# A change to a kernel

A Trainium2 kernel in raw Bass. Each change is traced through the code before it is run; then its result is given, and at the end why.

## The inputs

The reference program's inputs, by name, type and shape:

~~~text
x: float32 [12500, 128]
src: int32 [212500]
dst: int32 [212500]
edge_weight: float32 [212500]
L0_gnn_W1: float32 [128, 64]
L0_gnn_a_src1: float32 [64]
L0_gnn_a_dst1: float32 [64]
L0_gnn_b1: float32 [64]
L0_gnn_W2: float32 [64, 128]
L0_gnn_a_src2: float32 [128]
L0_gnn_a_dst2: float32 [128]
L0_gnn_b2: float32 [128]
L1_gnn_Wq: float32 [128, 128]
L1_gnn_bq: float32 [128]
L1_gnn_Wk: float32 [128, 128]
L1_gnn_bk: float32 [128]
L1_gnn_Wv: float32 [128, 128]
L1_gnn_bv: float32 [128]
L1_gnn_Wskip: float32 [128, 128]
L1_gnn_bskip: float32 [128]
L1_gnn_Wo: float32 [128, 128]
L1_gnn_bo: float32 [128]
L1_gnn_g1: float32 [128]
L1_gnn_b1: float32 [128]
L1_gnn_Wf1: float32 [128, 512]
L1_gnn_bf1: float32 [512]
L1_gnn_Wf2: float32 [512, 128]
L1_gnn_bf2: float32 [128]
L1_gnn_g2: float32 [128]
L1_gnn_b2: float32 [128]
L2_gnn_Wm: float32 [257, 128]
L2_gnn_bm: float32 [128]
L2_gnn_W1: float32 [256, 128]
L2_gnn_b1: float32 [128]
L2_gnn_W2: float32 [128, 128]
L2_gnn_b2: float32 [128]
~~~

## The kernel

This version passes the check below. Parts that the changes do not touch are left out, as marked.

~~~python
import concourse.bass as bass
from concourse import mybir
from contextlib import ExitStack
P = 128
G = 16
GE = G * P
SLOTS = 3
RING = 6
QUAD = 4
QUADS = G // QUAD
NT = 125
BANK = 512
BIG = 1e30
C_IN = 128
HID = 64
ROW1 = HID + 2
HEADS = 8
HD = C_IN // HEADS
# ... lines 19 to 38 left out
    where, at = {}, 0
# ... lines 40 to 43 left out
def build(nc, t, out):
    fp32, i32 = mybir.dt.float32, mybir.dt.int32
    ALU, ACT, AX = mybir.AluOpType, mybir.ActivationFunctionType, mybir.AxisListType
    DVE_ONLY, SP_ONLY = (mybir.EngineType.DVE,), (mybir.EngineType.SP,)
    ds = bass.ds
    N = t["x"].shape[0]
    E = t["src"].shape[0]
    NCH, NG = chunk_counts(E)
    EP = NCH * P
    NW = N + P
    assert NG >= 2 * SLOTS
    _, CONST = constants()
# ... lines 56 to 77 left out
    def sbuf(ctx, name, shape, dt=fp32):
        return ctx.enter_context(nc.sbuf_tensor(f"{name}_{ctx.number}", list(shape), dt))
    def psum(ctx, name, shape):
        return ctx.enter_context(nc.psum_tensor(f"{name}_{ctx.number}", list(shape), fp32))
    def sem(ctx, name):
        ctx.semaphores.append(nc.alloc_semaphore(f"{name}_{ctx.number}"))
        return ctx.semaphores[-1]
    def wait(eng, semaphore, value):
        if not isinstance(value, int) or value > 0:
            eng.wait_ge(semaphore, value)
# ... lines 88 to 92 left out
    def spread(ap, *dims):
        return bass.AP(ap.tensor, ap.offset, [list(ap.ap[0]), *[list(d) for d in dims]])
    def over_partitions(ap, n):
        return bass.AP(ap.tensor, ap.offset, [[0, n], *[list(d) for d in ap.ap]])
    def groups_loop(eng, body):
        for g in range(NG):
            body(g, g % SLOTS)
# ... lines 100 to 121 left out
        def link(self, instruction, apart=False):
            self.note(instruction)
            self.settle(apart)
    def uses(g, slot):
        return g // SLOTS if isinstance(g, int) else (g - slot) // SLOTS
# ... lines 127 to 144 left out
    acc = sbuf(whole, "acc", [P, 2, NW])
    src_idx = sbuf(whole, "src_idx", [P, NCH], i32)
    def const(name, rows=P, cols=None):
        at, n = CONST[name]
        return consts[0:rows, at:at + (cols or n)]
    ident, iota, ones = const("ident"), const("iota"), const("ones")
# ... lines 151 to 211 left out
    def prepare_and_first():
# ... lines 213 to 216 left out
        UNITS = [(group, part) for group in range(len(GROUPS)) for part in range(3)]
# ... lines 218 to 469 left out
    def nodes_second():
        TURNS = N // TURN
        with Phase() as ctx:
# ... lines 473 to 486 left out
            weights_in, bias_in, w_turned, w_T_copied, to_scores_made, weights_ready, ones_set = (
                sem(ctx, n) for n in ("weights_in", "bias_in", "w_turned", "w_T_copied", "to_scores_made", "weights_ready", "ones_set"))
            stored = [sem(ctx, f"stored{m}") for m in range(3)]
            turned, den_ready, rden_ready, divided, h_ready, parts_ready, scores_ready, src_ready, dst_turned, dst_copied = (
                sem(ctx, n) for n in ("turned", "den_ready", "rden_ready", "divided", "h_ready", "parts_ready", "scores_ready",
                                      "src_ready", "dst_turned", "dst_copied"))
# ... lines 493 to 496 left out
                def _(sp):
                    sp.dma_start(w[:], t["L0_gnn_W2"]).then_inc(weights_in, 16)
                    sp.dma_start(a[:, 0:1], t["L0_gnn_a_src2"].rearrange("(k a) -> k a", a=1)).then_inc(weights_in, 16)
                    sp.dma_start(a[:, 1:2], t["L0_gnn_a_dst2"].rearrange("(k a) -> k a", a=1)).then_inc(weights_in, 16)
                    sp.dma_start(bias[:], over_partitions(t["L0_gnn_b1"], NT)).then_inc(bias_in, 16)
                    sp.wait_ge(ones_set, 1)
                    for n in range(TURNS):
                        sp.wait_ge(src_ready, n + 1)
                        move_rows(sp, turn_rows(table1, n), rows[n % 3], stored[n % 3])
                    for m in range(3):
                        sp.wait_ge(stored[m], ROWS_MOVED * len(range(m, TURNS, 3)))
# ... lines 508 to 597 left out
    class Rows:
# ... lines 599 to 624 left out
        def act_scale(self, act, n, to, rows, kind=ACT.Identity):
            act.wait_ge(self.shift_ready, n + 1)
            for s in range(WIDE):
                last = nc.scalar.activation(to[:, s, :], rows[:, s, :], kind,
                                            bias=self.shift[n % 2][:, s:s + 1], scale=self.rstd[n % 2][:, s:s + 1])
            return last
    def nodes_third():
        TURNS = N // TURN
        QKV = 3 * C_IN
        with Phase() as ctx:
            w_gat = sbuf(ctx, "w_gat", [ROW1, C_IN + 1])
            bias = sbuf(ctx, "bias", [NT, C_IN])
# ... lines 637 to 655 left out
            weights_in, gat_in, gat_set, gat_ready, weights_ready = (
# ... lines 657 to 704 left out
                def _(pool):
                    over_tiles = lambda row: spread(row, [0, WIDE], [1, C_IN])
                    def shift_x(n):
                        pool.wait_ge(x_in[n % 3], ROWS_MOVED * (n // 3 + 1))
                        nc.gpsimd.tensor_tensor(x[n % 3][:], x[n % 3][:], over_tiles(bias[:]), ALU.add).then_inc(x_shifted, 1)
                    def add_bias(n):
                        pool.wait_ge(q_copied, n + 1)
                        nc.gpsimd.tensor_tensor(q[n % 2][:], q[n % 2][:], over_tiles(b_qkv[:, 0:C_IN]), ALU.add).then_inc(q_ready, 1)
                    pool.wait_ge(gat_in, 32)
                    shift_x(0)
                    shift_x(1)
                    pool.wait_ge(weights_ready, 1)
                    for n in range(TURNS):
                        if n + 2 < TURNS:
                            shift_x(n + 2)
                        add_bias(n)
# ... lines 721 to 819 left out
    class Softmax:
        def __init__(self, ctx, heads, begun):
            self.heads, self.rows, self.begun = heads, heads * G, begun
            H, R = self.heads, self.rows
# ... lines 824 to 829 left out
            self.last = sbuf(ctx, "last", [R, G])
            self.over_chunks = [sbuf(ctx, f"over_chunks{n}", [H, G + 1]) for n in range(SLOTS)]
            self.before = sbuf(ctx, "before", [R, 1])
            self.before_all = sbuf(ctx, "before_all", [R, G])
            self.expo = sbuf(ctx, "expo", [R, P + 1])
# ... lines 835 to 842 stand in the diff
            else:
                self.pick_chunk, self.pick_head = const("chunk_of_row"), const("head_of_row")
                self.pick_row, self.pick_feature = const("row_of_head", H), const("feature_of_row")
            names = ("score_ready", "turned_ready", "last_ready", "by_head", "running", "by_row",
                     "shifted", "exps_ready", "scales_ready", "by_edge", "weights_ready")
            (self.score_ready, self.turned_ready, self.last_ready, self.by_head, self.running,
             self.by_row, self.shifted, self.exps_ready, self.scales_ready, self.by_edge,
             self.weights_ready) = (sem(ctx, n) for n in names)
# ... lines 851 to 888 left out
        def dve_exponents(self, chain):
            chain.settle()
            nc.vector.tensor_tensor(self.expo[:, 0:P], self.turned[:], self.shift[:], ALU.subtract)
            nc.vector.tensor_scalar(self.expo[:, P:P + 1], self.before[:], self.shift[:, 0:1], 0.0, ALU.subtract, ALU.min).then_inc(self.shifted, 1)
        def dve_shift(self, dve, chain, g, slot):
            self.dve_before(dve, chain, g)
            self.dve_pick_before(chain)
# ... lines 896 to 904 stand in the diff
            nc.tensor.transpose(self.turned[:], self.score[:], ident).then_inc(self.turned_ready, 1)
        def pe_by_head(self, pe, g):
            pe.wait_ge(self.begun, 1)
            pe.wait_ge(self.last_ready, g + 1)
            nc.tensor.matmul(self.small[0:self.heads, 0:G], self.pick_head, self.last[:], start=True, stop=True).then_inc(self.by_head, 1)
        def pe_by_row(self, pe, g, slot):
            pe.wait_ge(self.begun, 1)
            pe.wait_ge(self.running, g + 1)
            nc.tensor.matmul(self.small[0:self.rows, G:2 * G], self.pick_row, self.over_chunks[slot][:, 0:G], start=True, stop=True).then_inc(self.by_row, 1)
        def pe_by_edge(self, pe, g):
# ... lines 915 to 929 stand in the diff
    fills = [0] * RING
    class Gathers:
# ... lines 932 to 950 left out
        _, values = nc.values_load_multi_w_load_instructions(
            base[0:1, ds(c, n)], engines=engines, min_val=0, max_val=N,
            skip_runtime_bounds_check_because="a dst, or N for padding")
        return values
    def edges_gat(first):
        with Phase() as ctx:
            begun = sem(ctx, "begun")
            sm = Softmax(ctx, 1, begun)
            gathers = Gathers([sbuf(ctx, f"rows{n}", [P, G, ROW1]) for n in range(SLOTS)])
            local = sbuf(ctx, "local", [P, NCH])
            copies = sbuf(ctx, "copies", [P, NCH])
            base = sbuf(ctx, "base", [1, NCH], i32)
            weight = [sbuf(ctx, f"weight{n}", [P, G]) for n in range(SLOTS)]
            dst_score = [sbuf(ctx, f"dst_score{n}", [P, G]) for n in range(SLOTS)]
            picked = sbuf(ctx, "picked", [P, 2, P])
            raw_score = sbuf(ctx, "raw_score", [P, G])
            minus = [sbuf(ctx, f"minus{n}", [P, G]) for n in range(SLOTS)]
            hot = [sbuf(ctx, f"hot{j}", [P, QUAD, P]) for j in range(QUADS)]
# ... lines 969 to 975 stand in the diff
            with nc.Block() as block:
                @block.sync
                def _(sp):
                    sp.dma_start(local[:], dst_local).then_inc(fixed_in, 16)
                    sp.dma_start(copies[:], last_local).then_inc(fixed_in, 16)
                    sp.dma_start(base[:], win_base.rearrange("(a c) -> a c", a=1)).then_inc(fixed_in, 16)
                    if first:
                        sp.wait_ge(begun, 1)
                        sp.dma_start(weight_row[0:E], t["edge_weight"]).then_inc(copied, 16)
                        sp.dma_start(weight_row[E:EP].rearrange("(a n) -> a n", a=1), pad_weight[:]).then_inc(copied, 16)
                    def body(g, slot):
                        sm.load(sp, g, slot)
                        if first:
                            ap = chunk_starts(g)
                            by_head = bass.AP(ap.tensor, ap.offset, [list(ap.ap[0]), [0, HEADS], list(ap.ap[1])])
                            sp.dma_start(seg_start[ds(g * G, G), :, :], by_head).then_inc(copied, 16)
                    groups_loop(sp, body)
                    if first:
                        sp.wait_ge(copied, 16 * (2 + NG))
                @block.gpsimd
                def _(pool):
                    gathers.run(pool, summed, QUADS, table1)
                @block.vector
                def _(dve):
# ... lines 1000 to 1015 stand in the diff
                        for q in range(0, G, 4):
                            at = load_bases(base, c0 + q, 4, DVE_ONLY)
                            for k in range(q, q + 4):
                                done[0] += 1
                                pick(c0 + k, k, slot, at[k - q]).then_inc(first, 1)
                                dve.wait_ge(first, done[0])
                    def add(g, slot, k, at):
                        if k % QUAD == 0:
                            dve.wait_ge(summed, g * QUADS + (k // QUAD + 1))
                        wait(dve, added, g * G + k)
# ... lines 1026 to 1028 left out
                    def body(g, slot, scores=True, sums=True):
                        behind = (slot + 1) % SLOTS
                        if scores:
                            chain.turn(g)
                        for k in range(G):
# ... lines 1034 to 1037 left out
                            if scores and sums and not (isinstance(g, int) and g == NG - 1):
                                if k % 4 == 0:
                                    ahead = load_bases(base, g * G + (k + G), 4, DVE_ONLY)
# ... lines 1041 to 1043 left out
                            if scores and k in AFTER:
                                what = AFTER[k]
                                if what == "score":
# ... lines 1047 to 1049 left out
                                    nc.vector.scalar_tensor_tensor(sm.score[:], raw_score[:], SLOPE, raw_score[:], ALU.mult, ALU.max).then_inc(sm.score_ready, 1)
                                elif what == "last":
                                    sm.dve_last(dve, chain, g, slot)
                                elif what == "running":
# ... lines 1054 to 1062 stand in the diff
                                    nc.vector.scalar_tensor_tensor(minus[slot][:], sm.edge_weights(), -1.0, twice, ALU.mult, ALU.mult)
                                    nc.vector.tensor_copy(sm.rescale[slot][:], sm.chunk_scales()).then_inc(sm.weights_ready, 1)
                    pick_first(0, 0)
                    pick_first(G, 1)
                    groups_loop(dve, lambda g, slot: body(g, slot, sums=not (isinstance(g, int) and g == 0)))
                    body(NG, NG % SLOTS, scores=False)
                    at = load_bases(base, NG * G - QUAD, QUAD, DVE_ONLY)
                    for n in range(QUAD):
# ... lines 1071 to 1077 stand in the diff
                            last = nc.scalar.activation(hot[j][:, n, :], iota, ACT.Abs, bias=local[:, ds(g * G + (j * QUAD + n), 1)], scale=-1.0)
                        last.then_inc(distance, 1)
                        act.wait_ge(distance, g * QUADS + (j + 1))
                        if j == 0:
                            act.wait_ge(sm.weights_ready, g + 1)
                        for n in range(QUAD):
                            k = j * QUAD + n
                            last = nc.scalar.activation(hot[j][:, n, :], hot[j][:, n, :], ACT.Relu,
                                                        bias=weight[slot][:, k:k + 1], scale=minus[slot][:, k:k + 1])
                        last.then_inc(hot_ready, 1)
                    def body(g, slot, scores=True, sums=True):
                        for j in range(QUADS):
                            if sums:
                                one_hot(g - 1, (slot - 1) % SLOTS, j)
                            if scores and j == 2:
                                sm.act_exp(act, g)
# ... lines 1094 to 1096 left out
                def _(pe):
                    pe.wait_ge(begun, 1)
                    def body(g, slot, scores=True, sums=True):
                        for k in range(G):
# ... lines 1101 to 1108 left out
                            if scores and k in AFTER:
                                what = AFTER[k]
# ... lines 1111 to 1120 left out
    def edges_transformer():
        PAIR = 2
        PAIRS = G // PAIR
        with Phase() as ctx:
            begun = sem(ctx, "begun")
            sm = Softmax(ctx, HEADS, begun)
# ... lines 1127 to 1133 stand in the diff
            q_win = [sbuf(ctx, f"q_win{n}", [P, QUAD, C_IN]) for n in range(2)]
            hot_T = [sbuf(ctx, f"hot_T{n}", [P, QUAD, P]) for n in range(2)]
            hot_T_ps = psum(ctx, "hot_T_ps", [P, QUAD, P])
            q_edge = psum(ctx, "q_edge", [P, QUAD, C_IN])
            window = psum(ctx, "window", [P, QUAD, PAIR, 2 * P])
            local_in = [sem(ctx, f"local_in{n}") for n in range(SLOTS)]
            q_win_in = [sem(ctx, f"q_win_in{n}") for n in range(2)]
            steps, distance, hot_ready, hot_T_turned, hot_T_ready, q_expanded, multiplied = (
# ... lines 1142 to 1148 stand in the diff
            with nc.Block() as block:
                @block.sync
                def _(sp):
                    def load_base(g):
                        wait(sp, added, (g - BASES + 1) * G)
# ... lines 1154 to 1157 left out
                    def load_group(g, slot):
                        wait(sp, hot_ready, (g - SLOTS + 1) * QUADS)
# ... lines 1160 to 1168 left out
                    def body(g, slot):
                        load_group(g, slot)
                        if g + 2 < NG:
                            load_base(g + 2)
                        if not isinstance(g, int) or g >= 1:
                            load_q(g - 1, 1)
                            load_q(g - 1, 2)
                            load_q(g - 1, 3)
                        load_q(g, 0)
# ... lines 1178 to 1181 left out
                def _(pool):
                    gathers.run(pool, summed, PAIRS, kv_rows)
                @block.vector
                def _(dve):
# ... lines 1186 to 1189 left out
                    def multiply(g, slot, j):
# ... lines 1191 to 1193 left out
                        nc.vector.tensor_tensor(k_rows, k_rows, q_edge[:], ALU.mult).then_inc(multiplied, 1)
                    def score(g, slot, j):
                        k_rows = gathers.of(g)[:, j * QUAD:(j + 1) * QUAD, 0:C_IN]
                        dve.wait_ge(multiplied, g * QUADS + (j + 1))
                        out_ = sm.score[:, j * QUAD * HEADS:(j + 1) * QUAD * HEADS]
                        last = nc.vector.tensor_reduce(
                            out_.rearrange("e (c h) -> e c h", h=HEADS),
                            k_rows.rearrange("e c (h d) -> e c h d", d=HD), axis=AX.X, op=ALU.add)
                        if j == QUADS - 1:
                            last.then_inc(sm.score_ready, 1)
                    def add(g, slot, j, n, at):
                        k = j * QUAD + n
                        if k % PAIR == 0:
                            dve.wait_ge(summed, g * PAIRS + (k // PAIR + 1))
                        wait(dve, added, g * G + k)
                        win = acc[:, :, ds(at[n], P)]
                        nc.vector.scalar_tensor_tensor(
                            win, win, sm.rescale[slot][:, k:k + 1],
                            window[:, k // PAIR % QUAD, k % PAIR, :].rearrange("f (a n) -> f a n", a=2),
# ... lines 1213 to 1220 stand in the diff
                            chain.turn(g)
                        for j in range(QUADS):
                            ahead, adding = quad(g, slot, j + 2), quad(g - 1, before, j - 1)
                            chained = there(g) and j == QUADS - 1
# ... lines 1225 to 1236 left out
                            if chained:
                                sm.dve_shifts(chain, slot)
                            if there(adding[0]):
                                add(*adding, 1, at)
                            if chained:
                                sm.dve_exponents(chain)
# ... lines 1243 to 1257 stand in the diff
                                sm.dve_last(dve, chain, g, slot)
                            elif there(g) and j == 2:
# ... lines 1260 to 1267 left out
                def _(act):
                    def one_hot(g, slot, j):
                        wait(act, summed, (g - SLOTS) * PAIRS + (j + 1) * (QUAD // PAIR))
                        if j == 0:
                            act.wait_ge(local_in[slot], (uses(g, slot) + 1) * 16)
                        quad = slice(j * QUAD, (j + 1) * QUAD)
                        for k in range(j * QUAD, (j + 1) * QUAD):
                            last = nc.scalar.activation(hot[slot][:, k, :], iota, ACT.Abs, bias=local[slot][:, k:k + 1], scale=-1.0)
                        last.then_inc(distance, 1)
                        act.wait_ge(distance, g * QUADS + (j + 1))
                        nc.scalar.activation(hot[slot][:, quad, :], hot[slot][:, quad, :], ACT.Relu, bias=1.0, scale=-1.0).then_inc(hot_ready, 1)
                    def copy_hot_T(g, j):
# ... lines 1280 to 1293 stand in the diff
                    one_hot(0, 0, 3)
                    def body(g, slot):
                        behind = (slot + 1) % SLOTS
                        for j in range(QUADS):
# ... lines 1298 to 1315 stand in the diff
                    def turn_hot(g, slot, j):
                        wait(pe, hot_T_ready, g * QUADS + j)
                        pe.wait_ge(hot_ready, g * QUADS + (j + 1))
# ... lines 1319 to 1326 left out
                            last = nc.tensor.matmul(q_edge[:, k, :], hot_T[j % 2][:, k, :], q_win[j % 2][:, k, :], start=True, stop=True)
                        last.then_inc(q_expanded, 1)
                    def sum_window(g, slot, j, n):
                        k = j * QUAD + n
# ... lines 1331 to 1337 stand in the diff
                        if k % PAIR == PAIR - 1:
                            last.then_inc(summed, 1)
# ... lines 1340 to 1342 left out
                    def body(g, slot):
                        for j in range(QUADS):
# ... lines 1345 to 1351 stand in the diff
                            if there(behind[0]):
# ... lines 1353 to 1358 stand in the diff
                            if there(now[0]):
                                sum_window(*now, 0)
                                sum_window(*now, 1)
# ... lines 1362 to 1367 stand in the diff
                    body(NG + 1, (NG + 1) % SLOTS)
    def nodes_fourth():
# ... lines 1370 to 1651 left out
                            times_w_src(k - 3)
                        if there(k - 1):
                            turn_sum2(k - 1)
# ... lines 1655 to 1662 stand in the diff
            gathers = Gathers([sbuf(ctx, f"rows{n}", [P, G, C_IN]) for n in range(SLOTS)])
            last_at = [sbuf(ctx, f"last_at{n}", [P, G]) for n in range(SLOTS)]
            start = [sbuf(ctx, f"start{n}", [P, GE]) for n in range(SLOTS)]
# ... lines 1666 to 1670 left out
            hot = [sbuf(ctx, f"hot{j}", [P, QUAD, P]) for j in range(QUADS)]
            COLUMNS = 3
            message = [psum(ctx, f"message{n}", [C_IN, QUAD * P]) for n in range(COLUMNS)]
            turned = [psum(ctx, f"turned{n}", [P, QUAD, C_IN]) for n in range(2)]
# ... lines 1675 to 1682 stand in the diff
                    step(*(((at - back) // QUADS, (at - back) // QUADS % SLOTS, (at - back) % QUADS) if 0 <= at - back < NG * QUADS else None
                           for back in range(BACK + 1)))
            with nc.Block() as block:
                @block.sync
                def _(sp):
                    sp.dma_start(base[:], win_base.rearrange("(a c) -> a c", a=1)).then_inc(fixed_in, 16)
                    sp.dma_start(w_edge[:], t["L2_gnn_Wm"][2 * C_IN:2 * C_IN + 1, :]).then_inc(fixed_in, 16)
                    def body(g, slot):
                        load_edges(sp, g, slot, last_at, last_local, local_in, hot_ready)
                        wait(sp, scanned, (g - SLOTS + 1) * QUADS)
                        edges = ds(g * GE, GE)
                        sp.dma_start(start[slot][:], over_partitions(start_row[edges], P)).then_inc(start_in[slot], 16)
                        sp.dma_start(edge_w[slot][:], over_partitions(weight_row[edges], 1)).then_inc(start_in[slot], 16)
                    groups_loop(sp, body)
                @block.gpsimd
                def _(pool):
                    gathers.run(pool, messages, QUADS, zs_rows)
                @block.vector
                def _(dve):
                    nc.vector.memset(run_max[QUADS - 1][:, QUAD * P - 1:QUAD * P], -BIG).then_inc(begun, 1)
                    nc.vector.memset(acc[:, 0, :], 0.0).then_inc(begun, 1)
                    dve.wait_ge(begun, 2)
                    dve.wait_ge(fixed_in, 32)
                    def step(now, one_back, two_back, three_back, four_back, five_back):
                        if now:
                            g, slot, j = now
                            if j == 0:
                                dve.wait_ge(start_in[slot], (uses(g, slot) + 1) * 32)
                            dve.wait_ge(messages, g * QUADS + (j + 1))
                            wait(dve, turned_ready, (g - 1) * QUADS + (j + 1))
                            wait(dve, scanned, g * QUADS + j)
# ... lines 1714 to 1725 stand in the diff
                            dve.wait_ge(summed, g * QUADS + (j + 1))
                            for k in range(QUAD):
                                wait(dve, added, g * G + (j * QUAD + k))
                                win = acc[:, 0, ds(at[k], P)]
                                nc.vector.tensor_tensor(win, win, window[:, (g * QUADS + j) % COLUMNS, k, :], ALU.add).then_inc(added, 1)
                    steps(dve, step)
# ... lines 1732 to 1737 stand in the diff
                            wait(act, summed, g * QUADS + (j - 1))
                            nc.scalar.activation(max_rows[j % 2][:], turned[j % 2][:], ACT.Copy).then_inc(max_ready, 1)
                    steps(act, step)
                @block.tensor
                def _(pe):
                    pe.wait_ge(begun, 1)
# ... lines 1744 to 1773 left out
    def nodes_fifth():
        TURNS = N // TURN
        with Phase() as ctx:
# ... lines 1777 to 1796 left out
            with nc.Block() as block:
# ... lines 1798 to 1834 left out
                def _(pool):
                    pool.wait_ge(bias_in, 48)
                    for n in range(TURNS):
                        pool.wait_ge(x_in[n % 3], ROWS_MOVED * (n // 3 + 1))
                        nc.gpsimd.tensor_tensor(x[n % 3][:], x[n % 3][:], spread(b_2[:], [0, WIDE], [1, C_IN]), ALU.add).then_inc(x_shifted, 1)
# ... lines 1840 to 1867 left out
                def _(act):
# ... lines 1869 to 1874 left out
                    def scale(n):
# ... lines 1876 to 1911 left out
    def edges_mean():
        with Phase() as ctx:
            begun = sem(ctx, "begun")
            gathers = Gathers([sbuf(ctx, f"rows{n}", [P, G, C_IN]) for n in range(SLOTS)])
            local = [sbuf(ctx, f"local{n}", [P, G]) for n in range(SLOTS)]
            base = sbuf(ctx, "base", [1, NCH], i32)
            hot = [sbuf(ctx, f"hot{j}", [P, QUAD, P]) for j in range(QUADS)]
            window = psum(ctx, "window", [C_IN, QUADS, QUAD, P])
# ... lines 1920 to 1931 stand in the diff
                @block.vector
                def _(dve):
                    nc.vector.memset(acc[:, 0, :], 0.0).then_inc(begun, 1)
# ... lines 1935 to 1945 stand in the diff
                        for n in range(QUAD):
                            k = j * QUAD + n
                            win = acc[:, 0, ds(at[n], P)]
                            wait(dve, added, 2 * (g * G + k) - 1)
                            nc.vector.tensor_tensor(win, win, window[:, j, n, :], ALU.add).then_inc(added, 1)
                            win = acc[0:1, 1, ds(at[n], P)]
                            wait(dve, added, 2 * (g * G + k))
                            nc.vector.tensor_tensor(win, win, count[:, j, n, :], ALU.add).then_inc(added, 1)
# ... lines 1954 to 1966 stand in the diff
                    adds(NG - 1, (NG - 1) % SLOTS, QUADS - 2)
                    adds(NG - 1, (NG - 1) % SLOTS, QUADS - 1)
                @block.tensor
                def _(pe):
                    pe.wait_ge(begun, 1)
                    def body(g, slot):
                        for j in range(QUADS):
                            gathers.landed(pe, g, j)
                            pe.wait_ge(hot_ready, g * QUADS + (j + 1))
                            wait(pe, added, 2 * ((g - 1) * G + (j + 1) * QUAD))
                            for n in range(QUAD):
                                nc.tensor.matmul(window[:, j, n, :], gathers.of(g)[:, j * QUAD + n, :], hot[j][:, n, :], start=True, stop=True)
                            nc.tensor.matmul(count[:, j, :, :], ones[:, 0:1], hot[j][:], start=True, stop=True).then_inc(summed, 1)
                    groups_loop(pe, body)
    def nodes_last():
        TURNS = N // TURN
        with Phase() as ctx:
# ... lines 1984 to 1989 left out
            turned, count_ready, rcount_ready, out_ready = (sem(ctx, n) for n in ("turned", "count_ready", "rcount_ready", "out_ready"))
# ... lines 1991 to 1993 left out
                def _(sp):
                    def load_x(n):
                        move_rows(sp, x[n % 4], turn_rows(x3, n), x_in[n % 4])
                    for n in range(4):
                        load_x(n)
                    for n in range(TURNS):
                        sp.wait_ge(out_ready, n + 1)
                        move_rows(sp, turn_rows(out, n), xn[n % 4], stored[n % 4])
                        if n + 4 < TURNS:
                            load_x(n + 4)
                    for m in range(4):
                        sp.wait_ge(stored[m], ROWS_MOVED * len(range(m, TURNS, 4)))
# ... lines 2006 to 2027 left out
                def _(pe):
                    for n in range(TURNS):
                        wait(pe, out_ready, n - 2)
                        for s in range(WIDE):
                            nc.tensor.transpose(sums_ps[n % 3][0:NT, s, :], of_tile(acc[:, 0, cols(n)], s), ident)
                        for s in range(WIDE):
                            last = nc.tensor.matmul(count_ps[n % 3][0:NT, s:s + 1], of_tile(acc[0:1, 1, cols(n)], s), ones[0:1, 0:1], start=True, stop=True)
                        last.then_inc(turned, 1)
# ... lines 2036 to 2061 left out
~~~

## The check

Each version is built for the chip and then run in the instruction-level simulator with its race detector on. The run must end, and the outputs must be finite and agree with the reference within bounds. A version can fail by a data race, a semaphore race, a deadlock, NaN or inf, wrong values, a read of memory that it has not written, or a refusal by the build. The simulator fills memory that was never written with NaN and refuses most reads of bytes that still belong to an earlier tile. The race detector takes semaphore waits and drains, with what follows from them, as order. Queue order serves between TensorE's matmuls and transposes, except in the row-tile case below; on another engine it does not order a compute instruction's write after an earlier compute instruction's read, whatever the distance. It also counts as data races, when nothing orders them, two engines on one PSUM bank and 32-partition quadrant, reads included; two matmuls from different row tiles of one tiling mode into one bank and quadrant; and two Pool instructions in which different Q7 cores both read or both write the same 16 partitions, the cores being counted from each operand's start partition. A wait on an engine's compute instruction covers its earlier compute instructions. Most reads of SBUF or PSUM bytes last written under another tensor's name are refused, padding included.

## Change 1, to the kernel above

~~~diff
--- before.py
+++ after.py
@@ -835,8 +835,9 @@
             self.exps = sbuf(ctx, "exps", [R, P + 1])
             self.scales = sbuf(ctx, "scales", [R, G])
             self.rescale = [sbuf(ctx, f"rescale{n}", [P, G]) for n in range(SLOTS)]
-            self.turned = psum(ctx, "turned", [R, P])
-            self.small = psum(ctx, "small", [P, 3 * G + R])
+            chain_ps = psum(ctx, "chain_ps", [P, BANK])
+            self.turned, self.small = chain_ps[0:R, 0:P], chain_ps[:, P:P + 3 * G]
+            self.by_edge_ps = psum(ctx, "by_edge_ps", [P, BANK])
             if heads == 1:
                 self.pick_chunk, self.pick_head = const("ident", R, G), const("ones", R, 1)
                 self.pick_row, self.pick_feature = const("ones", 1, R), const("ones", R, P)
@@ -896,9 +897,6 @@
             self.dve_maxima(chain, slot)
             self.dve_shifts(chain, slot)
             self.dve_exponents(chain)
-        def dve_scales(self, dve, g):
-            dve.wait_ge(self.exps_ready, g + 1)
-            nc.vector.tensor_scalar(self.scales[:], self.pick_chunk, self.exps[:, P:P + 1], None, ALU.mult).then_inc(self.scales_ready, 1)
         def pe_turn(self, pe, g):
             pe.wait_ge(self.begun, 1)
             pe.wait_ge(self.score_ready, g + 1)
@@ -915,15 +913,17 @@
             R = self.rows
             pe.wait_ge(self.begun, 1)
             pe.wait_ge(self.exps_ready, g + 1)
-            nc.tensor.transpose(self.small[:, 3 * G:3 * G + R], self.exps[:, 0:P], ident[0:R, 0:R])
+            nc.tensor.transpose(self.edge_weights(), self.exps[:, 0:P], ident[0:R, 0:R])
             pe.wait_ge(self.begun, 1)
             pe.wait_ge(self.scales_ready, g + 1)
             nc.tensor.matmul(self.small[:, 2 * G:3 * G], self.pick_feature, self.scales[:], start=True, stop=True).then_inc(self.by_edge, 1)
         def act_exp(self, act, g):
             act.wait_ge(self.shifted, g + 1)
             nc.scalar.activation(self.exps[:], self.expo[:], ACT.Exp).then_inc(self.exps_ready, 1)
+            act.wait_ge(self.exps_ready, g + 1)
+            nc.scalar.activation(self.scales[:], self.pick_chunk, ACT.Identity, scale=self.exps[:, P:P + 1]).then_inc(self.scales_ready, 1)
         def edge_weights(self):
-            return self.small[:, 3 * G:3 * G + self.rows]
+            return self.by_edge_ps[:, 0:self.rows]
         def chunk_scales(self):
             return self.small[:, 2 * G:3 * G]
     rows_in = [[nc.alloc_semaphore(f"rows_in{n}_{j}") for j in range(QUADS)] for n in range(RING)]
@@ -969,7 +969,11 @@
             pad_weight = sbuf(ctx, "pad_weight", [1, EP - E])
             copied = sem(ctx, "copied")
             window = psum(ctx, "window", [P, QUADS, QUAD, P])
+            iota_ps = psum(ctx, "iota_ps", [P, BANK])[:, 0:P]
+            half = sbuf(ctx, "half", [P, 1])
+            half_set = sem(ctx, "half_set")
             fixed_in = sem(ctx, "fixed_in")
+            copies_ready = sem(ctx, "copies_ready")
             first, steps = sem(ctx, "first"), sem(ctx, "steps")
             distance, hot_ready, summed, added = (sem(ctx, n) for n in ("distance", "hot_ready", "summed", "added"))
             AFTER = {1: "score", 3: "last", 5: "running", 7: "shift", 11: "scales", 14: "weights"}
@@ -1000,16 +1004,16 @@
                     chain = Chain(dve, steps)
                     if first:
                         nc.vector.memset(pad_weight[:], 0.0)
+                    nc.vector.memset(half[:], 0.5).then_inc(half_set, 1)
                     sm.dve_begin().then_inc(begun, 1)
                     nc.vector.memset(acc[:, 1, N:NW], 0.0)
                     nc.vector.memset(acc[:, 0, :], 0.0)
                     dve.wait_ge(begun, 1)
                     dve.wait_ge(fixed_in, 48)
-                    nc.vector.tensor_scalar(copies[:], copies[:], 0.0, 1.0, ALU.is_ge, ALU.add).then_inc(begun, 1)
-                    dve.wait_ge(begun, 2)
+                    dve.wait_ge(copies_ready, 2)
                     def pick(c, k, slot, at):
                         return nc.vector.scalar_tensor_tensor(
-                            picked[:, k % 2, :], iota, local[:, ds(c, 1)], acc[:, 1, ds(at, P)],
+                            picked[:, k % 2, :], iota_ps, local[:, ds(c, 1)], acc[:, 1, ds(at, P)],
                             ALU.is_equal, ALU.mult, accum_out=dst_score[slot][:, k:k + 1])
                     done = [0]
                     def pick_first(c0, slot):
@@ -1054,9 +1058,7 @@
                                     sm.dve_running(dve, chain, g, slot)
                                 elif what == "shift":
                                     sm.dve_shift(dve, chain, g, slot)
-                                elif what == "scales":
-                                    sm.dve_scales(dve, g)
-                                else:
+                                elif what == "weights":
                                     dve.wait_ge(sm.by_edge, g + 1)
                                     twice = copies[:, ds(g * G, G)]
                                     nc.vector.tensor_tensor(weight[slot][:], sm.edge_weights(), twice, ALU.mult)
@@ -1071,7 +1073,12 @@
                         add(NG - 1, (NG - 1) % SLOTS, G - QUAD + n, at[n])
                 @block.scalar
                 def _(act):
+                    nc.scalar.activation(iota_ps, iota, ACT.Copy)
+                    act.wait_ge(half_set, 1)
                     act.wait_ge(fixed_in, 48)
+                    nc.scalar.activation(copies[:], copies[:], ACT.Sign, bias=half[:]).then_inc(copies_ready, 1)
+                    act.wait_ge(copies_ready, 1)
+                    nc.scalar.activation(copies[:], copies[:], ACT.Copy, bias=1.5, scale=0.5).then_inc(copies_ready, 1)
                     def one_hot(g, slot, j):
                         wait(act, summed, (g - 1) * QUADS + (j + 1))
                         for n in range(QUAD):
@@ -1127,7 +1134,8 @@
             gathers = Gathers([sbuf(ctx, f"rows{n}", [P, G, 2 * C_IN]) for n in range(SLOTS)])
             hot = [sbuf(ctx, f"hot{n}", [P, G, P]) for n in range(SLOTS)]
             local = [sbuf(ctx, f"local{n}", [P, G]) for n in range(SLOTS)]
-            weight = sbuf(ctx, "weight", [P, G, HD, HEADS])
+            WEIGHTS = 6
+            weight = sbuf(ctx, "weight", [P, WEIGHTS * QUAD, HD, HEADS])
             BASES = 6
             base = sbuf(ctx, "base", [1, BASES * G], i32)
             base_in = [sem(ctx, f"base_in{n}") for n in range(BASES)]
@@ -1142,7 +1150,6 @@
                 sem(ctx, n) for n in ("steps", "distance", "hot_ready", "hot_T_turned", "hot_T_ready",
                                       "q_expanded", "multiplied"))
             v_weighted, summed, added = (sem(ctx, n) for n in ("v_weighted", "summed", "added"))
-            last_weights = sem(ctx, "last_weights")
             there = lambda g: not isinstance(g, int) or 0 <= g < NG
             def quad(g, slot, j):
                 return g + j // QUADS, (slot + j // QUADS) % SLOTS, j % QUADS
@@ -1213,8 +1220,8 @@
                             ALU.mult, ALU.add).then_inc(added, 1)
                     def weigh(g, slot, j):
                         v_rows = gathers.of(g)[:, j * QUAD:(j + 1) * QUAD, C_IN:2 * C_IN].rearrange("e c (d h) -> e c d h", h=HEADS)
-                        w = weight[:, j * QUAD:(j + 1) * QUAD, :, :]
-                        nc.vector.tensor_tensor(v_rows, v_rows, w, ALU.mult).then_inc(v_weighted, 1)
+                        w = sm.edge_weights()[:, j * QUAD * HEADS:(j + 1) * QUAD * HEADS]
+                        nc.vector.tensor_tensor(v_rows, v_rows, spread(w, [HEADS, QUAD], [0, HD], [1, HEADS]), ALU.mult).then_inc(v_weighted, 1)
                     def body(g, slot):
                         before = (slot - 1) % SLOTS
                         if there(g):
@@ -1243,15 +1250,11 @@
                             if there(g - 1):
                                 if j == 0:
                                     dve.wait_ge(sm.weights_ready, g)
-                                elif j == QUADS - 1:
-                                    dve.wait_ge(last_weights, g)
                                 weigh(g - 1, before, j)
                             if there(adding[0]):
                                 add(*adding, 2, at)
                             if there(g) and j == 2:
                                 sm.dve_running(dve, chain, g, slot)
-                            elif chained:
-                                sm.dve_scales(dve, g)
                             if there(adding[0]):
                                 add(*adding, 3, at)
                             if there(g) and j == 1:
@@ -1280,14 +1283,15 @@
                         act.wait_ge(hot_T_turned, g * QUADS + (j + 1))
                         wait(act, q_expanded, g * QUADS + (j - 1))
                         nc.scalar.activation(hot_T[j % 2][:], hot_T_ps[:], ACT.Copy).then_inc(hot_T_ready, 1)
-                    def copy_weights(g, slot, part):
-                        chunks = slice(0, G - QUAD) if part == 0 else slice(G - QUAD, G)
-                        n = chunks.stop - chunks.start
-                        w = sm.edge_weights()[:, chunks.start * HEADS:chunks.stop * HEADS]
-                        return nc.scalar.activation(weight[:, chunks, :, :], spread(w, [HEADS, n], [0, HD], [1, HEADS]), ACT.Copy)
-                    def last_quad_weights(g, slot):
-                        wait(act, summed, g * PAIRS)
-                        copy_weights(g, slot, 1).then_inc(last_weights, 1)
+                    def copy_weights(g):
+                        w = sm.edge_weights()
+                        at, done = g * QUADS % WEIGHTS, 0
+                        while done < QUADS:
+                            n = min(QUADS - done, WEIGHTS - at)
+                            last = nc.scalar.activation(weight[:, at * QUAD:(at + n) * QUAD, :, :], spread(w[:, done * QUAD * HEADS:(done + n) * QUAD * HEADS],
+                                                                                                          [HEADS, n * QUAD], [0, HD], [1, HEADS]), ACT.Copy)
+                            at, done = (at + n) % WEIGHTS, done + n
+                        return last
                     for j in range(3):
                         one_hot(0, 0, j)
                         copy_hot_T(0, j)
@@ -1298,18 +1302,15 @@
                             ahead = quad(g, slot, j + 3)
                             if there(ahead[0]):
                                 copy_hot_T(ahead[0], ahead[2])
-                            if j == 0 and there(g - 1):
-                                last_quad_weights(g - 1, (slot - 1) % SLOTS)
                             if j == QUADS - 1:
                                 sm.act_exp(act, g)
                             if there(g + 1):
                                 one_hot(g + 1, behind, j)
                         act.wait_ge(sm.by_edge, g + 1)
-                        wait(act, summed, g * PAIRS - QUAD // PAIR)
+                        wait(act, summed, (g - 1) * PAIRS + (2 * QUADS - WEIGHTS) * (QUAD // PAIR))
                         nc.scalar.activation(sm.rescale[slot][:], sm.chunk_scales(), ACT.Copy)
-                        copy_weights(g, slot, 0).then_inc(sm.weights_ready, 1)
+                        copy_weights(g).then_inc(sm.weights_ready, 1)
                     groups_loop(act, body)
-                    last_quad_weights(NG - 1, (NG - 1) % SLOTS)
                 @block.tensor
                 def _(pe):
                     pe.wait_ge(begun, 1)
@@ -1331,7 +1332,7 @@
                         pe.wait_ge(v_weighted, g * QUADS + (k // QUAD + 1))
                         if k % PAIR == 0:
                             wait(pe, added, g * G + (k - QUAD * PAIR + PAIR))
-                        w = weight[:, k, :, :].rearrange("e d h -> e (d h)")
+                        w = weight[:, (g * G + k) % (WEIGHTS * QUAD), :, :].rearrange("e d h -> e (d h)")
                         to = window[:, k // PAIR % QUAD, k % PAIR, :]
                         nc.tensor.matmul(to[:, 0:P], gathers.of(g)[:, k, C_IN:2 * C_IN], hot[slot][:, k, :], start=True, stop=True)
                         last = nc.tensor.matmul(to[:, P:2 * P], w, hot[slot][:, k, :], start=True, stop=True)
@@ -1345,7 +1346,6 @@
                             ahead = quad(g, slot, j + 3)
                             behind, now = quad(g - 1, (slot - 1) % SLOTS, j - 1), quad(g - 1, (slot - 1) % SLOTS, j)
                             if there(g) and j == 2:
-                                wait(pe, last_weights, g)
                                 sm.pe_by_head(pe, g)
                             if there(ahead[0]):
                                 turn_hot(*ahead)
@@ -1353,6 +1353,7 @@
                                 sum_window(*behind, 2)
                                 sum_window(*behind, 3)
                             if there(g) and j == 1:
+                                wait(pe, sm.weights_ready, g)
                                 sm.pe_turn(pe, g)
                             if there(ahead[0]):
                                 expand_q(ahead[0], ahead[2])
@@ -1362,6 +1363,7 @@
                             if there(g) and j == 2:
                                 sm.pe_by_row(pe, g, slot)
                             elif there(g) and j == 3:
+                                wait(pe, v_weighted, g * QUADS)
                                 sm.pe_by_edge(pe, g)
                     groups_loop(pe, body)
                     body(NG, NG % SLOTS)
@@ -1655,8 +1657,12 @@
     def load_edges(sp, g, slot, local, local_from, local_in, one_hots):
         wait(sp, one_hots, (g - SLOTS + 1) * QUADS)
         sp.dma_start(local[slot][:], local_from[:, ds(g * G, G)]).then_inc(local_in[slot], 16)
-    def one_hots(out_, at):
-        return nc.vector.tensor_tensor(out_, spread(iota, [0, QUAD], [1, P]), spread(at, [1, QUAD], [0, P]), ALU.is_equal)
+    def one_hots(act, out_, at, distance, quads):
+        for n in range(QUAD):
+            last = nc.scalar.activation(out_[:, n, :], iota, ACT.Abs, bias=at[:, n:n + 1], scale=-1.0)
+        last.then_inc(distance, 1)
+        act.wait_ge(distance, quads)
+        return nc.scalar.activation(out_[:], out_[:], ACT.Relu, bias=1.0, scale=-1.0)
     def edges_max():
         with Phase() as ctx:
             begun = sem(ctx, "begun")
@@ -1675,8 +1681,8 @@
             window = psum(ctx, "window", [C_IN, COLUMNS, QUAD, P])
             fixed_in = sem(ctx, "fixed_in")
             local_in, start_in = ([sem(ctx, f"{n}{m}") for m in range(SLOTS)] for n in ("local_in", "start_in"))
-            messages, scanned, turned_ready, max_ready, hot_ready, summed, added = (
-                sem(ctx, n) for n in ("messages", "scanned", "turned_ready", "max_ready", "hot_ready", "summed", "added"))
+            messages, scanned, turned_ready, max_ready, distance, hot_ready, summed, added = (
+                sem(ctx, n) for n in ("messages", "scanned", "turned_ready", "max_ready", "distance", "hot_ready", "summed", "added"))
             BACK = 5
             def steps(eng, step):
                 for at in range(NG * QUADS + BACK):
@@ -1714,12 +1720,6 @@
                             nc.vector.tensor_tensor_scan(
                                 run_max[j][:], start[slot][:, j * QUAD * P:(j + 1) * QUAD * P], message[(g * QUADS + j) % COLUMNS][:],
                                 run_max[(j - 1) % QUADS][:, QUAD * P - 1:QUAD * P], ALU.add, ALU.max).then_inc(scanned, 1)
-                        if three_back:
-                            g, slot, j = three_back
-                            if j == 0:
-                                dve.wait_ge(local_in[slot], (uses(g, slot) + 1) * 16)
-                            wait(dve, summed, (g - 1) * QUADS + (j + 1))
-                            one_hots(hot[j][:], last_at[slot][:, j * QUAD:(j + 1) * QUAD]).then_inc(hot_ready, 1)
                         if five_back:
                             g, slot, j = five_back
                             at = load_bases(base, g * G + j * QUAD, QUAD, DVE_ONLY)
@@ -1732,6 +1732,12 @@
                 @block.scalar
                 def _(act):
                     def step(now, one_back, two_back, three_back, four_back, five_back):
+                        if two_back:
+                            g, slot, j = two_back
+                            if j == 0:
+                                act.wait_ge(local_in[slot], (uses(g, slot) + 1) * 16)
+                            wait(act, summed, (g - 1) * QUADS + (j + 1))
+                            one_hots(act, hot[j], last_at[slot][:, j * QUAD:(j + 1) * QUAD], distance, g * QUADS + (j + 1)).then_inc(hot_ready, 1)
                         if three_back:
                             g, slot, j = three_back
                             act.wait_ge(turned_ready, g * QUADS + (j + 1))
@@ -1920,12 +1926,20 @@
             count = psum(ctx, "count", [1, QUADS, QUAD, P])
             fixed_in = sem(ctx, "fixed_in")
             local_in = [sem(ctx, f"local_in{m}") for m in range(SLOTS)]
-            hot_ready, summed, added = (sem(ctx, n) for n in ("hot_ready", "summed", "added"))
+            distance, hot_ready, summed, added = (sem(ctx, n) for n in ("distance", "hot_ready", "summed", "added"))
             with nc.Block() as block:
                 @block.sync
                 def _(sp):
                     sp.dma_start(base[:], win_base.rearrange("(a c) -> a c", a=1)).then_inc(fixed_in, 16)
                     groups_loop(sp, lambda g, slot: load_edges(sp, g, slot, local, dst_local, local_in, hot_ready))
+                @block.scalar
+                def _(act):
+                    def body(g, slot):
+                        act.wait_ge(local_in[slot], (uses(g, slot) + 1) * 16)
+                        for j in range(QUADS):
+                            wait(act, summed, (g - 1) * QUADS + (j + 1))
+                            one_hots(act, hot[j], local[slot][:, j * QUAD:(j + 1) * QUAD], distance, g * QUADS + (j + 1)).then_inc(hot_ready, 1)
+                    groups_loop(act, body)
                 @block.gpsimd
                 def _(pool):
                     gathers.run(pool, summed, QUADS, h3_rows)
@@ -1935,11 +1949,6 @@
                     nc.vector.memset(acc[0:1, 1, :], 0.0).then_inc(begun, 1)
                     dve.wait_ge(begun, 2)
                     dve.wait_ge(fixed_in, 16)
-                    def hots(g, slot, j):
-                        if j == 0:
-                            dve.wait_ge(local_in[slot], (uses(g, slot) + 1) * 16)
-                        wait(dve, summed, (g - 1) * QUADS + (j + 1))
-                        one_hots(hot[j][:], local[slot][:, j * QUAD:(j + 1) * QUAD]).then_inc(hot_ready, 1)
                     def adds(g, slot, j):
                         at = load_bases(base, g * G + j * QUAD, QUAD, DVE_ONLY)
                         dve.wait_ge(summed, g * QUADS + (j + 1))
@@ -1954,13 +1963,9 @@
                     def quad(g, slot, j):
                         return g + j // QUADS, (slot + j // QUADS) % SLOTS, j % QUADS
                     there = lambda g: not isinstance(g, int) or 0 <= g < NG
-                    for j in range(2):
-                        hots(0, 0, j)
                     def body(g, slot):
                         for j in range(QUADS):
-                            ahead, behind = quad(g, slot, j + 2), quad(g, slot, j - 2)
-                            if there(ahead[0]):
-                                hots(*ahead)
+                            behind = quad(g, slot, j - 2)
                             if there(behind[0]):
                                 adds(*behind)
                     groups_loop(dve, body)
~~~

### Trace

1. The diff, hunk by hunk.
- Softmax init: `turned` and `small` share one bank, `chain_ps`. The edge weights move to `by_edge_ps`.
- `dve_scales` goes. `act_exp` now also writes `scales` and increments `scales_ready`.
- GAT names: `iota_ps` (PSUM), `half`, `half_set`, `copies_ready`.
- GAT DVE: the `copies` arithmetic leaves, `pick` reads `iota_ps`, the "scales" branch goes.
- GAT ACT: fills `iota_ps`, computes `copies`.
- Transformer: `weight` becomes a ring of 6 quads, `last_weights` goes, `weigh` reads PSUM, and PE gains waits on `weights_ready` and `v_weighted`.
- `edges_max` and `edges_mean`: one-hots move from DVE to ACT, with a `distance` semaphore.

2. PSUM space. Transformer: `chain_ps` 1, `by_edge_ps` 1, `hot_T_ps` 4·128·4 = 2 KiB so 1, `q_edge` 1, `window` 4·2·256·4 = 8 KiB so 4. The sum is 8 banks of 8. GAT: 1 + 1 + 4 + 1 = 7. Untouched `edges_max` already takes 3 + 2 + 3 = 8, which leaves no room for a kernel-wide PSUM tensor. It fits. SBUF `weight` grows from 8 to 12 KiB; several buffers are not printed, so the total cannot be formed.

3. Does sharing `chain_ps` let PE write while another engine reads? Within one group the order is `pe_turn`, `last_ready`, `pe_by_head`, `running`, `pe_by_row`, `shifted`, `exps_ready`, `scales_ready`, `pe_by_edge`. Each PE write waits on an engine instruction that follows the reads. The bodies of `dve_last`, `dve_running` and `dve_before` are left out. Across groups in GAT, `pe_turn(g+1)` waits `score_ready` ≥ g+2. That increment is issued on DVE after group g's "weights" reads of `chunk_scales()`, so it covers them. In the transformer ACT reads `chunk_scales()`, and `wait(pe, sm.weights_ready, g)` stands before `pe_turn(g)`; `copy_weights` increments it after the rescale copy. All matmuls into the bank start at row 0, each is its own start/stop group, and nothing accumulates.

4. `by_edge_ps` in the transformer: written by PE, read by ACT and then DVE. DVE body g waits `weights_ready` ≥ g before `weigh(g-1, 0)`, so ACT's read is over. PE waits `v_weighted` ≥ 4g before `pe_by_edge(g)`, so all four `weigh(g-1, j)` are over. ACT's next read waits `by_edge` ≥ g+1. The three engines alternate.

5. Can the new waits deadlock? For g = 5, PE at j = 3 runs `sum_window(4, 3, n=0)`, which already waits `v_weighted` ≥ 4·4+4 = 20, the same 20 that the added wait names. `pe_turn(5)` waits `weights_ready` ≥ 5, but at j = 0 PE ran `sum_window(4, 0)`, needing `v_weighted` ≥ 17, which DVE gives only after `weights_ready` ≥ 5. Neither wait adds a dependence.

6. The ring. g = 0: at 0, 4 quads. g = 1: at 4, 2 quads (chunks 16–23), then 2 at 0. g = 2: at 8 % 6 = 2, 4 quads. PE reads `(g*G + k) % 24`: g = 1, k = 0 gives 16 and k = 8 gives 0, which agree. Group g overwrites quads 4g−6 to 4g−3, the last being quad 1 of group g−1. ACT waits `summed` ≥ 8(g−1) + (8−6)·2 = 8(g−1)+4, exactly that quad. PE reaches it in body g at j = 2, before `pe_by_edge(g)` at j = 3, so ACT is not held for ever. The last group follows the same arithmetic. `rescale[slot]` was last read by adds of g−3; PE's sums of g−1 waited on `added` far beyond those.

7. Is `weigh` legal? One input is SBUF and one PSUM, which is within the VectorE limit of one PSUM tensor input. The spread has three free dimensions, [8,4], [0,16], [1,8]; the Trainium skill (DVE: scalar operands, raw-bit mode, write accounting and state across instructions) gives the tensor_tensor layout three 3-D patterns, partitions being counted apart. Element (c, d, h) reads weight c·8+h, as the old copy held.

8. `act_exp`: `scales` reads `exps[:, P:P+1]` after `act.wait_ge(self.exps_ready, g + 1)`, so the same-engine read is fenced. The output is `pick_chunk` times the scalar, as before. Overwriting `exps` and `scales` for g+1 follows `shifted`, which follows `by_row(g+1)`, issued on PE after `pe_by_edge(g)` with its `scales_ready` wait. The lost DVE wait on `exps_ready` also protected `expo`; DVE now gets the order from `by_edge` in GAT and `weights_ready` in the transformer, before the next exponents.

9. `copies`: `Sign(x + 0.5)` gives −1 for −1 and +1 for x ≥ 0; `0.5*s + 1.5` gives 1 or 2, the old `is_ge` plus 1. That needs no value in [−0.5, 0), and an index array has none. ACT waits `half_set`, `fixed_in` ≥ 48, then `copies_ready` ≥ 1 between the two. DVE waits 2. That wait also covers the earlier unsignalled write of `iota_ps`, same name, columns 0:P.

10. What went with `dve.wait_ge(begun, 2)`? It covered `memset(acc[:, 1, N:NW])` and `memset(acc[:, 0, :])`, issued after `dve_begin`. The remaining `begun` ≥ 1 does not, nor does `copies_ready`, whose `half_set` came earlier. Is a read exposed? The first `pick(0, 0, 0, at[0])` reads `acc[:, 1, at:at+128]`. A base is "a dst, or N for padding", and chunk 0 is real edges, so with destination-sorted edges it sits near 0, away from N:NW and from plane 0. Right after it, `dve.wait_ge(first, done[0])` with 1 waits on a DVE instruction later than both memsets. Every later pick and add is covered. Only a detector taking the dynamic slice as the full row would object; the data order itself is unprinted.

11. GAT order without "scales": DVE at k = 14 waits `by_edge` ≥ g+1; PE needs `scales_ready` from ACT, which needs `shifted` from k = 7. The cycle does not close. `weight[slot]` reuse follows `by_edge`, which implies ACT reached `act_exp(g)`, past the one-hots of g−3. `pad_weight` and `half` are set before `dve_begin`, so `begun` ≥ 1 covers SP's read of `pad_weight`.

12. `edges_max`: ACT at quad q writes `hot[j]` after `summed` ≥ q−3, that is quad q−4, whose buffer it is. `distance` climbs by one per quad and is waited at q+1. Relu(1−|x|) is the exact one-hot for integers, and −1 gives 0. `load_edges` waits `hot_ready` ≥ 4(g−2), which covers Abs's reads of the slot. ACT at step t needs quad t−6 summed, which does not depend on ACT's later steps. DVE keeps its own waits on `scanned`, `turned_ready`, `summed` and `added`.

13. `edges_mean`: ACT waits `local_in` per group and `summed` ≥ 4(g−1)+j+1. PE waits `hot_ready` and `added`. DVE trails two quads and drains with the last two `adds`. For g = 0 nothing waits on later work. The buffers are fenced as in step 12.

14. Weighing. No printed access is left open. The riskiest is the first `pick` against the `acc` memsets; its concrete address keeps it apart, and `dve.wait_ge(first, done[0])` closes the rest. Smaller doubts are the unprinted Softmax reads of the shared bank and the SBUF growth. The forecast is a pass.

Verdict before the run: it passes the check (chance of passing: 77 in 100).

### Result

The version passed the check. It also gave the right result on a Trainium2 chip.

## Why change 1 passed

A near version failed with a data race:

~~~text
PsumBankConflict: PSUM bank conflict (core 0): Activation READ(small_7) and the earlier DVE READ(small_7) both use PSUM bank 1, partitions 0-31, and nothing orders them: the earlier instruction is DVE instruction #10868 and engine Activation is only synchronized with DVE instructions through #10865.
Prior Instruction I-118909 : DVE TensorTensor wait:S[by_edge_7]>=1 out=[dt.float32@rows0_7_set+128:[[4096, 128], [256, 4], [1, 128]]] in=[dt.float32@rows0_7_set+128:[[4096, 128], [256, 4], [1, 128]], dt.float32@small_7_set+48:[[304, 128], [8, 4], [0, 16], [1, 8]]] op=AluOpType.mult  update:S[v_weighted_7]++1
[cut]
~~~

From that version to this one (the hunks that bear on the fault; 8 others are left out):

~~~diff
--- before.py
+++ after.py
@@ -836,6 +836,7 @@
             self.scales = sbuf(ctx, "scales", [R, G])
             self.rescale = [sbuf(ctx, f"rescale{n}", [P, G]) for n in range(SLOTS)]
-            self.turned = psum(ctx, "turned", [R, P])
-            self.small = psum(ctx, "small", [P, 3 * G + 2 * R])
+            chain_ps = psum(ctx, "chain_ps", [P, BANK])
+            self.turned, self.small = chain_ps[0:R, 0:P], chain_ps[:, P:P + 3 * G]
+            self.by_edge_ps = psum(ctx, "by_edge_ps", [P, BANK])
             if heads == 1:
                 self.pick_chunk, self.pick_head = const("ident", R, G), const("ones", R, 1)
@@ -913,5 +914,5 @@
             pe.wait_ge(self.begun, 1)
             pe.wait_ge(self.exps_ready, g + 1)
-            nc.tensor.transpose(self.edge_weights(g), self.exps[:, 0:P], ident[0:R, 0:R])
+            nc.tensor.transpose(self.edge_weights(), self.exps[:, 0:P], ident[0:R, 0:R])
             pe.wait_ge(self.begun, 1)
             pe.wait_ge(self.scales_ready, g + 1)
@@ -922,7 +923,6 @@
             act.wait_ge(self.exps_ready, g + 1)
             nc.scalar.activation(self.scales[:], self.pick_chunk, ACT.Identity, scale=self.exps[:, P:P + 1]).then_inc(self.scales_ready, 1)
-        def edge_weights(self, g):
-            at = 3 * G + g % 2 * self.rows
-            return self.small[:, at:at + self.rows]
+        def edge_weights(self):
+            return self.by_edge_ps[:, 0:self.rows]
         def chunk_scales(self):
             return self.small[:, 2 * G:3 * G]
@@ -1223,6 +1221,5 @@
                     def weigh(g, slot, j):
                         v_rows = gathers.of(g)[:, j * QUAD:(j + 1) * QUAD, C_IN:2 * C_IN].rearrange("e c (d h) -> e c d h", h=HEADS)
-                        w = sm.edge_weights(g)[:, j * QUAD * HEADS:(j + 1) * QUAD * HEADS]
-                        dve.wait_ge(sm.by_edge, g + 1)
+                        w = sm.edge_weights()[:, j * QUAD * HEADS:(j + 1) * QUAD * HEADS]
                         nc.vector.tensor_tensor(v_rows, v_rows, spread(w, [HEADS, QUAD], [0, HD], [1, HEADS]), ALU.mult).then_inc(v_weighted, 1)
                     def body(g, slot):
@@ -1252,4 +1249,6 @@
                                 sm.dve_exponents(chain)
                             if there(g - 1):
+                                if j == 0:
+                                    dve.wait_ge(sm.weights_ready, g)
                                 weigh(g - 1, before, j)
                             if there(adding[0]):
@@ -1285,12 +1284,13 @@
                         wait(act, q_expanded, g * QUADS + (j - 1))
                         nc.scalar.activation(hot_T[j % 2][:], hot_T_ps[:], ACT.Copy).then_inc(hot_T_ready, 1)
-                    def copy_weights(g, slot, part):
-                        chunks = slice(0, G - QUAD) if part == 0 else slice(G - QUAD, G)
-                        n = chunks.stop - chunks.start
-                        w = sm.edge_weights(g)[:, chunks.start * HEADS:chunks.stop * HEADS]
-                        return nc.scalar.activation(weight[:, chunks, :, :], spread(w, [HEADS, n], [0, HD], [1, HEADS]), ACT.Copy)
-                    def last_quad_weights(g, slot):
-                        wait(act, summed, g * PAIRS)
-                        copy_weights(g, slot, 1).then_inc(last_weights, 1)
+                    def copy_weights(g):
+                        w = sm.edge_weights()
+                        at, done = g * QUADS % WEIGHTS, 0
+                        while done < QUADS:
+                            n = min(QUADS - done, WEIGHTS - at)
+                            last = nc.scalar.activation(weight[:, at * QUAD:(at + n) * QUAD, :, :], spread(w[:, done * QUAD * HEADS:(done + n) * QUAD * HEADS],
+                                                                                                          [HEADS, n * QUAD], [0, HD], [1, HEADS]), ACT.Copy)
+                            at, done = (at + n) % WEIGHTS, done + n
+                        return last
                     for j in range(3):
                         one_hot(0, 0, j)
@@ -1303,6 +1303,4 @@
                             if there(ahead[0]):
                                 copy_hot_T(ahead[0], ahead[2])
-                            if j == 0 and there(g - 1):
-                                last_quad_weights(g - 1, (slot - 1) % SLOTS)
                             if j == QUADS - 1:
                                 sm.act_exp(act, g)
@@ -1310,9 +1308,8 @@
                                 one_hot(g + 1, behind, j)
                         act.wait_ge(sm.by_edge, g + 1)
-                        wait(act, summed, g * PAIRS - QUAD // PAIR)
+                        wait(act, summed, (g - 1) * PAIRS + (2 * QUADS - WEIGHTS) * (QUAD // PAIR))
                         nc.scalar.activation(sm.rescale[slot][:], sm.chunk_scales(), ACT.Copy)
-                        copy_weights(g, slot, 0).then_inc(sm.weights_ready, 1)
+                        copy_weights(g).then_inc(sm.weights_ready, 1)
                     groups_loop(act, body)
-                    last_quad_weights(NG - 1, (NG - 1) % SLOTS)
                 @block.tensor
                 def _(pe):
@@ -1359,4 +1354,5 @@
                                 sum_window(*behind, 3)
                             if there(g) and j == 1:
+                                wait(pe, sm.weights_ready, g)
                                 sm.pe_turn(pe, g)
                             if there(ahead[0]):
@@ -1368,6 +1364,5 @@
                                 sm.pe_by_row(pe, g, slot)
                             elif there(g) and j == 3:
-                                wait(pe, v_weighted, (g - 1) * QUADS)
-                                wait(pe, last_weights, g - 1)
+                                wait(pe, v_weighted, g * QUADS)
                                 sm.pe_by_edge(pe, g)
                     groups_loop(pe, body)
~~~

The easiest place to break is the transformer's `by_edge_ps`, which ACT reads in `copy_weights` and DVE reads in `weigh`. Two engines on one PSUM bank and quadrant collide even when both only read. The message applies that rule, and the Trainium skill's PSUM page measures the same on trn2.

In the near version `weigh` waited only `dve.wait_ge(sm.by_edge, g + 1)`. ACT also starts its reads from `by_edge`, so nothing ordered the two readers. The message names the DVE `TensorTensor` that waits `by_edge_7]>=1`, at offset 48 = 3·G: this is `weigh` for group 0, quad 0. The ACT read is not named. It is likely the rescale copy or a weight copy of that group.

Here `dve.wait_ge(sm.weights_ready, g)` comes before `weigh(g - 1, before, j)` at j = 0. ACT increments that semaphore on the last activation of `copy_weights`, and `last_quad_weights` no longer exists to read late. In the other direction, `wait(pe, v_weighted, g * QUADS)` before `sm.pe_by_edge(pe, g)` holds the next write, and through `by_edge` ACT's next weight read, until all four `weigh` calls are done.

The second bank keeps the next group's chain writes away from `weigh`. `wait(pe, sm.weights_ready, g)` before `sm.pe_turn(pe, g)` protects ACT's `chunk_scales()` read in the first bank.

The trace in hindsight. The forecast was right. Step 4 decided it, with step 3 for the chain bank: the three-engine alternation is what the near version lacked. Recounted and found sound: 8 and 7 banks, the 20 and 17 of step 5, the ring's 8(g−1)+4, and q−3 and t−6 in step 12.

Step 2 has one false word, "Untouched `edges_max`": change 1 moves its one-hots to ACT, though its PSUM tensors stay as they were.

Step 14 ranked the first `pick` against the `acc` memsets as riskiest; the near run points at step 4's pair instead. Step 10 rested on a guess about base values, and step 3 on left-out Softmax bodies. The pass settles the SBUF space doubt and shows no reported race at the first `pick`.

To carry over. When a change gives a PSUM bank and quadrant a second reading engine, check that waits or drains, with what follows from them (directly or through another engine), put one reader after the other's last read, and the next write after both; a shared wait on the producer orders neither reader against the other.
